# Recommender scoring: mean-bag embeddings, table lookups and a two-layer MLP

A Trainium2 kernel in raw Bass, and a series of changes to it. Each change is traced through the code, then its result is given.

The batch of 512 is split into phase A and phase B. In each phase, 80 chunks of 128 multi-hot rows are loaded by the sync queue, converted in place from int32 to fp32 by the vector engine, and multiplied into director and actor PSUM banks two chunks (a pair) at a time. Every conversion adds one to `x_float`, and the tensor queue waits on that count before each pair. Between pairs the tensor queue issues the small layer matmuls, and the scalar engine copies PSUM to SBUF. The vector engine divides by the bag counts, adds into `h1` and sums the scores. The kernel is raw, so explicit semaphores and the order within each queue order everything, and the vector queue and the tensor queue each wait on counts that the other produces.

## The reference

~~~python
import numpy as np
import jax
import jax.numpy as jnp
def _softmax(x, axis=-1):
    return jax.nn.softmax(x, axis=axis)
def _gelu(x):
    return jax.nn.gelu(x, approximate=True)
def _silu(x):
    return jax.nn.silu(x)
def _sigmoid(x):
    return jax.nn.sigmoid(x)
def _layernorm(x, axis=-1, eps=1e-05):
    m = jnp.mean(x, axis=axis, keepdims=True)
    v = jnp.var(x, axis=axis, keepdims=True)
    return (x - m) / jnp.sqrt(v + eps)
def _scatter_add(tgt, idx, src, axis=0):
    return tgt.at[idx].add(src)
def _segment_sum(src, seg, n):
    return jax.ops.segment_sum(src, seg, n)
kernel_name = 'mk_rec_standalone_d1_rec_r8_082f31'
def setup_inputs(seed: int=0):
    np.random.seed(seed)
    _w = jnp.asarray
    def _rec_inputs():
        import jax
        import jax.numpy as jnp
        _rk = jax.random.key(seed)
        r_x = jax.random.randint(jax.random.fold_in(_rk, 1), (512, 10246), 0, 2, jnp.int32)
        return r_x
    r_x = _rec_inputs()
    def _L0_rec_setup():
        import jax, jax.numpy as jnp
        import numpy as np
        B = 2048
        D = 32
        def _mean_bag(multi_hot_f, W):
            out = multi_hot_f @ W.T
            return out / jnp.sum(multi_hot_f, axis=1, keepdims=True)
        key = jax.random.key(seed)
        ks = jax.random.split(key, 16)
        s = 0.02
        inp = {'x': jax.random.randint(ks[0], (B, 10246), 0, 2, dtype=jnp.int64) if jax.config.jax_enable_x64 else jax.random.randint(ks[0], (B, 10246), 0, 2, dtype=jnp.int32), 'emb_rate': jax.random.normal(ks[1], (6, D), jnp.float32) * s, 'W_genre': jax.random.normal(ks[2], (D, 25), jnp.float32) * s, 'W_director': jax.random.normal(ks[3], (D, 2186), jnp.float32) * s, 'W_actor': jax.random.normal(ks[4], (D, 8030), jnp.float32) * s, 'emb_gender': jax.random.normal(ks[5], (2, D), jnp.float32) * s, 'emb_age': jax.random.normal(ks[6], (7, D), jnp.float32) * s, 'emb_occ': jax.random.normal(ks[7], (21, D), jnp.float32) * s, 'emb_area': jax.random.normal(ks[8], (3402, D), jnp.float32) * s, 'W1': jax.random.normal(ks[9], (64, 8 * D), jnp.float32) * s, 'b1': jnp.zeros((64,), jnp.float32), 'W2': jax.random.normal(ks[10], (64, 64), jnp.float32) * s, 'b2': jnp.zeros((64,), jnp.float32), 'Wout': jax.random.normal(ks[11], (1, 64), jnp.float32) * s, 'bout': jnp.zeros((1,), jnp.float32)}
        return inp
    _L0_rec_all = _L0_rec_setup()
    _L0_rec_in = {k: v for k, v in _L0_rec_all.items() if k in ('emb_rate', 'W_genre', 'W_director', 'W_actor', 'emb_gender', 'emb_age', 'emb_occ', 'emb_area', 'W1', 'b1', 'W2', 'b2', 'Wout', 'bout')}
    del _L0_rec_all
    return {'r_x': r_x, 'L0_rec_emb_rate': _L0_rec_in['emb_rate'], 'L0_rec_W_genre': _L0_rec_in['W_genre'], 'L0_rec_W_director': _L0_rec_in['W_director'], 'L0_rec_W_actor': _L0_rec_in['W_actor'], 'L0_rec_emb_gender': _L0_rec_in['emb_gender'], 'L0_rec_emb_age': _L0_rec_in['emb_age'], 'L0_rec_emb_occ': _L0_rec_in['emb_occ'], 'L0_rec_emb_area': _L0_rec_in['emb_area'], 'L0_rec_W1': _L0_rec_in['W1'], 'L0_rec_b1': _L0_rec_in['b1'], 'L0_rec_W2': _L0_rec_in['W2'], 'L0_rec_b2': _L0_rec_in['b2'], 'L0_rec_Wout': _L0_rec_in['Wout'], 'L0_rec_bout': _L0_rec_in['bout']}
def reference(r_x, L0_rec_emb_rate, L0_rec_W_genre, L0_rec_W_director, L0_rec_W_actor, L0_rec_emb_gender, L0_rec_emb_age, L0_rec_emb_occ, L0_rec_emb_area, L0_rec_W1, L0_rec_b1, L0_rec_W2, L0_rec_b2, L0_rec_Wout, L0_rec_bout):
    import jax
    import jax.numpy as jnp
    def _L0_rec_ref(x, emb_rate, W_genre, W_director, W_actor, emb_gender, emb_age, emb_occ, emb_area, W1, b1, W2, b2, Wout, bout):
        import jax, jax.numpy as jnp
        import numpy as np
        B = 2048
        D = 32
        def _mean_bag(multi_hot_f, W):
            out = multi_hot_f @ W.T
            return out / jnp.sum(multi_hot_f, axis=1, keepdims=True)
        rate_idx = x[:, 0]
        genre = x[:, 1:26].astype(jnp.float32)
        director = x[:, 26:2212].astype(jnp.float32)
        actor = x[:, 2212:10242].astype(jnp.float32)
        gender_idx = x[:, 10242]
        age_idx = x[:, 10243]
        occ_idx = x[:, 10244]
        area_idx = x[:, 10245]
        item_emb = jnp.concatenate([emb_rate[rate_idx], _mean_bag(genre, W_genre), _mean_bag(director, W_director), _mean_bag(actor, W_actor)], axis=1)
        user_emb = jnp.concatenate([emb_gender[gender_idx], emb_age[age_idx], emb_occ[occ_idx], emb_area[area_idx]], axis=1)
        h = jnp.concatenate([item_emb, user_emb], axis=1)
        h = jax.nn.relu(h @ W1.T + b1)
        h = jax.nn.relu(h @ W2.T + b2)
        return h @ Wout.T + bout
    y = _L0_rec_ref(r_x, L0_rec_emb_rate, L0_rec_W_genre, L0_rec_W_director, L0_rec_W_actor, L0_rec_emb_gender, L0_rec_emb_age, L0_rec_emb_occ, L0_rec_emb_area, L0_rec_W1, L0_rec_b1, L0_rec_W2, L0_rec_b2, L0_rec_Wout, L0_rec_bout)
    return y
_drawn_inputs = setup_inputs
def setup_inputs(seed=0):
    import zlib
    import numpy as np
    out = dict(_drawn_inputs(seed))
    spreads = {'L0_rec_b1': (0.0, 0.1), 'L0_rec_b2': (0.0, 0.1)}
    factors = {'L0_rec_emb_rate': 5.955,
     'L0_rec_W_genre': 8.0,
     'L0_rec_W_director': 176.995,
     'L0_rec_W_actor': 200.0,
     'L0_rec_emb_gender': 3.702,
     'L0_rec_emb_age': 4.55,
     'L0_rec_emb_occ': 7.127,
     'L0_rec_emb_area': 6.097}
    for name, (base, spread) in spreads.items():
        noise = np.random.default_rng([zlib.crc32(name.encode()), seed]).standard_normal(out[name].shape)
        drawn = base * np.exp(spread * noise) if base else spread * noise
        out[name] = jnp.asarray(drawn.astype(out[name].dtype))
    for name, factor in factors.items():
        out[name] = (out[name] * factor).astype(out[name].dtype)
    return out
~~~

## The kernel

This version passes the check below.

~~~python
import concourse.bass as bass
from concourse import mybir
from contextlib import ExitStack
P = 128
BATCH = 512
BLOCKS = BATCH // P
D = 32
HID = 64
BAG = D + 1
Z = HID + 1
GENRE, DIRECTOR, ACTOR = 25, 2186, 8030
AREA_ROWS = 3402
TABLES = (6, 2, 7, 21)
TROWS = sum(TABLES)
DIR_CHUNKS = DIRECTOR // P
DIR_REST = DIRECTOR - DIR_CHUNKS * P
ACT_CHUNKS = -(-ACTOR // P)
CHUNKS = 1 + DIR_CHUNKS + ACT_CHUNKS
STREAMED = CHUNKS - 1
GENRE_AT, TABLE_AT = 32, 64
PAIR = 2
assert STREAMED % PAIR == 0
A, B = 0, 1
PHASE_BLOCKS = (range(0, BLOCKS - 1), range(BLOCKS - 1, BLOCKS))
WIDTH = [len(b) * P for b in PHASE_BLOCKS]
FIRST = [b[0] * P for b in PHASE_BLOCKS]
X_AT = [BATCH, BATCH + STREAMED * WIDTH[A]]
X_COLS = BATCH + STREAMED * BATCH
SLOTS = 4
A_GROUP = 4
A_LOOPS = STREAMED // (A_GROUP * SLOTS)
A_BEFORE = 3
assert A_LOOPS * A_GROUP * SLOTS == STREAMED
B_LOADS = [16, 16, 16, 8, 8, 4, 4, 4, 2, 1, 1]
assert sum(B_LOADS) == STREAMED
B_STEP = 4
B_STEPS = [min(B_STEP, n) for n in B_LOADS for _ in range(0, n, B_STEP)]
COLS = {"idx": (0, 4), "tables": (4, 4 + P), "w1_area": (0, HID), "r_genre": (HID, HID + Z)}
PCOLS = max(b for _, b in COLS.values())
for _name, _n in (("w1_tables", HID), ("r_director", Z), ("r_actor", Z), ("w2", Z), ("wout", Z)):
    COLS[_name] = (PCOLS, PCOLS + _n)
    PCOLS += _n
def chunk_at(phase, c):
    return X_AT[phase] + (c - 1) * WIDTH[phase]
def build(nc, x_rows, area_index, weights, params, emb_area, out):
    fp32 = mybir.dt.float32
    int32 = mybir.dt.int32
    ALU = mybir.AluOpType
    ACT = mybir.ActivationFunctionType
    with ExitStack() as ctx:
        def sb(name, shape, dt=fp32):
            return ctx.enter_context(nc.sbuf_tensor(name, shape, dt))
        def sem(name):
            return ctx.enter_context(nc.semaphore(name))
        x = sb("x", [P, X_COLS], fp32)
        x_int = x[:, :].bitcast(int32)
        w = sb("w", [P, CHUNKS * BAG])
        par = sb("par", [P, PCOLS])
        ident = sb("ident", [P, P])
        area_raw = sb("area_raw", [P, BLOCKS], int32)
        area_clamped = sb("area_clamped", [P, BLOCKS])
        area_wrap = sb("area_wrap", [P, BLOCKS])
        area_row = sb("area_row", [P, BLOCKS], int32)
        area_emb = sb("area_emb", [P, BLOCKS * D])
        area_t = sb("area_t", [BAG, BATCH])
        clamped = sb("clamped", [P, BATCH])
        is_row = sb("is_row", [P, BATCH])
        onehot = sb("onehot", [P, BATCH])
        table_t = sb("table_t", [P, BATCH])
        genre_sum = sb("genre_sum", [BAG, BATCH])
        director_sum = sb("director_sum", [P, BATCH])
        actor_sum = sb("actor_sum", [P, BATCH])
        recip = sb("recip", [P, 3, BLOCKS])
        h1 = sb("h1", [P, BLOCKS, HID])
        h1_t = sb("h1_t", [Z, BATCH])
        scored = sb("scored", [P, BLOCKS, Z])
        y = sb("y", [P, BLOCKS])
        bank = [ctx.enter_context(nc.psum_tensor(name, [P, BATCH], fp32)) for name in (
            "ps_actor_a", "ps_actor_b", "ps_director_a", "ps_director_b", "ps_genre", "ps_table", "ps_area", "ps_user")]
        ps_actor = bank[0:2]
        ps_director = bank[2:4]
        ps_genre, ps_table, ps_area, ps_user = bank[4:8]
        def blocks_of(t):
            return t[:, :].rearrange("p (c n) -> p c n", c=BLOCKS)
        ps_z = [blocks_of(ps_table), blocks_of(ps_user)]
        ps_h1 = [ps_genre, ps_area]
        ps_h2 = [blocks_of(ps_director[A]), blocks_of(ps_actor[A])]
        ps_user = blocks_of(ps_user)
        def col(name, rows=slice(0, P)):
            a, b = COLS[name]
            return par[rows, a:b]
        area_index_in = sem("area_index_in")
        params_in = sem("params_in")
        weights_in = [sem(f"weights_in{i}") for i in range(3)]
        mixed_in = sem("mixed_in")
        a_in = [sem(f"a_in{s}") for s in range(SLOTS)]
        b_in = [sem(f"b_in{i}") for i in range(len(B_LOADS))]
        x_float = sem("x_float")
        zeroed = sem("zeroed")
        ident_zero = sem("ident_zero")
        ident_ready = sem("ident_ready")
        area_step = sem("area_step")
        area_gathered = sem("area_gathered")
        hot_step = sem("hot_step")
        onehot_ready = sem("onehot_ready")
        table_picked = sem("table_picked")
        table_copied = sem("table_copied")
        area_turned = sem("area_turned")
        area_copied = sem("area_copied")
        user_done = sem("user_done")
        user_copied = sem("user_copied")
        genre_done = sem("genre_done")
        genre_copied = sem("genre_copied")
        director_done = sem("director_done")
        director_copied = sem("director_copied")
        actor_done = sem("actor_done")
        actor_copied = sem("actor_copied")
        z_done = [sem(f"z_done{bag}") for bag in range(3)]
        recip_done = [sem(f"recip_done{bag}") for bag in range(3)]
        mean_added = [sem(f"mean_added{bag}") for bag in range(3)]
        h1_turned = sem("h1_turned")
        h1_copied = sem("h1_copied")
        h2_done = sem("h2_done")
        scores_summed = sem("scores_summed")
        out_done = sem("out_done")
        W_PARTS = [0, 1 + DIR_CHUNKS, 1 + DIR_CHUNKS + ACT_CHUNKS // 2, CHUNKS]
        block = ctx.enter_context(nc.Block())
        @block.sync
        def _(sync):
            sync.dma_start(x_int[:, 0:BATCH], x_rows[:, 0:BATCH]).then_inc(mixed_in, 16)
            n = A_GROUP * WIDTH[A]
            for s in range(SLOTS):
                at = chunk_at(A, 1 + A_GROUP * s)
                sync.dma_start(x_int[:, at:at + n], x_rows[:, at:at + n]).then_inc(a_in[s], 16)
            with sync.Fori(1, A_LOOPS) as k:
                for s in range(SLOTS):
                    sync.wait_ge(a_in[s], k * 16)
                    at = k * (SLOTS * n) + chunk_at(A, 1 + A_GROUP * s)
                    sync.dma_start(x_int[:, bass.ds(at, n)], x_rows[:, bass.ds(at, n)]).then_inc(a_in[s], 16)
            c = 1
            for i, chunks in enumerate(B_LOADS):
                if i < SLOTS:
                    sync.wait_ge(a_in[i], A_LOOPS * 16)
                at, n = chunk_at(B, c), chunks * WIDTH[B]
                sync.dma_start(x_int[:, at:at + n], x_rows[:, at:at + n]).then_inc(b_in[i], 16)
                c += chunks
            sync.wait_ge(scores_summed, BLOCKS)
            sync.dma_start(out, y[:, :]).then_inc(out_done, 16)
            sync.wait_ge(out_done, 16)
        @block.scalar
        def _(act):
            act.dma_start(area_raw[:, :], area_index).then_inc(area_index_in, 16)
            act.dma_start(par[:, :], params).then_inc(params_in, 16)
            for i in range(3):
                a, b = W_PARTS[i] * BAG, W_PARTS[i + 1] * BAG
                act.dma_start(w[:, a:b], weights[:, a:b]).then_inc(weights_in[i], 16)
            act.wait_ge(table_picked, 1)
            nc.scalar.copy(table_t[:, :], ps_table[:, :]).then_inc(table_copied, 1)
            act.wait_ge(genre_done, 1)
            nc.scalar.copy(genre_sum[:, :], ps_genre[0:BAG, :]).then_inc(genre_copied, 1)
            act.wait_ge(area_turned, 1)
            nc.scalar.copy(area_t[0:D, :], ps_area[0:D, :]).then_inc(area_copied, 1)
            act.wait_ge(zeroed, 4)
            for phase in (A, B):
                cs = slice(FIRST[phase], FIRST[phase] + WIDTH[phase])
                act.wait_ge(director_done, phase + 1)
                for half in (0, 64):
                    nc.scalar.copy(director_sum[half:half + BAG, cs], ps_director[phase][half:half + BAG, 0:WIDTH[phase]])\
                        .then_inc(director_copied, 1)
                if phase == B:
                    act.wait_ge(h1_turned, 1)
                    nc.scalar.activation(h1_t[0:HID, 0:WIDTH[A]], ps_h1[A][0:HID, 0:WIDTH[A]], ACT.Relu)\
                        .then_inc(h1_copied, 1)
                act.wait_ge(actor_done, phase + 1)
                for half in (0, 64) if phase == A else (64,):
                    nc.scalar.copy(actor_sum[half:half + BAG, cs], ps_actor[phase][half:half + BAG, 0:WIDTH[phase]])\
                        .then_inc(actor_copied, 1)
            act.wait_ge(h1_turned, 2)
            nc.scalar.activation(h1_t[0:HID, FIRST[B]:BATCH], ps_h1[B][0:HID, 0:WIDTH[B]], ACT.Relu)\
                .then_inc(h1_copied, 1)
        @block.gpsimd
        def _(pool):
            pool.memset(ident[:, :], 0.0).then_inc(ident_zero, 1)
            pool.wait_ge(ident_zero, 1)
            pool.affine_select(out=ident[:, :], in_=ident[:, :], compare_op=ALU.not_equal, fill=1.0,
                               base=0, pattern=[[-1, P]], channel_multiplier=1).then_inc(ident_ready, 1)
            pool.memset(director_sum[:, :], 0.0).then_inc(zeroed, 1)
            pool.wait_ge(zeroed, 1)
            pool.memset(actor_sum[:, :], 0.0).then_inc(zeroed, 1)
            pool.wait_ge(zeroed, 2)
            pool.memset(area_t[D:D + 1, :], 1.0).then_inc(zeroed, 1)
            pool.wait_ge(zeroed, 3)
            pool.memset(h1_t[HID:HID + 1, :], 1.0).then_inc(zeroed, 1)
            pool.wait_ge(area_step, 3)
            for c in range(BLOCKS):
                pool.indirect_dma_start(area_emb[:, c * D:(c + 1) * D], None, emb_area,
                                        bass.IndirectOffsetOnAxis(ap=area_row[:, c:c + 1], axis=0))\
                    .then_inc(area_gathered, 16)
        @block.vector
        def _(dve):
            dve.wait_ge(area_index_in, 16)
            nc.vector.tensor_scalar(area_clamped[:, :], area_raw[:, :], float(-AREA_ROWS),
                                    float(AREA_ROWS - 1), ALU.max, ALU.min).then_inc(area_step, 1)
            dve.wait_ge(area_step, 1)
            nc.vector.tensor_scalar(area_wrap[:, :], area_clamped[:, :], 0.0, float(AREA_ROWS),
                                    ALU.is_lt, ALU.mult).then_inc(area_step, 1)
            dve.wait_ge(area_step, 2)
            nc.vector.tensor_tensor(area_row[:, :], area_clamped[:, :], area_wrap[:, :],
                                    ALU.add).then_inc(area_step, 1)
            dve.wait_ge(mixed_in, 16)
            nc.vector.tensor_copy(x[:, 0:BATCH], x_int[:, 0:BATCH]).then_inc(x_float, 1)
            dve.wait_ge(params_in, 16)
            dve.wait_ge(x_float, 1)
            rows = slice(TABLE_AT, TABLE_AT + TROWS)
            nc.vector.tensor_scalar(clamped[rows, :], x[rows, 0:BATCH], par[rows, 0:1], par[rows, 1:2],
                                    ALU.max, ALU.min).then_inc(hot_step, 1)
            dve.wait_ge(hot_step, 1)
            nc.vector.tensor_scalar(is_row[rows, :], clamped[rows, :], par[rows, 2:3], None,
                                    ALU.is_equal).then_inc(hot_step, 1)
            dve.wait_ge(hot_step, 2)
            nc.vector.scalar_tensor_tensor(onehot[rows, :], clamped[rows, :], par[rows, 3:4], is_row[rows, :],
                                           ALU.is_equal, ALU.add).then_inc(onehot_ready, 1)
            def convert_a(first, end):
                with dve.Fori(first, end) as k:
                    for s in range(SLOTS):
                        dve.wait_ge(a_in[s], k * 16 + 16)
                        for j in range(0, A_GROUP, PAIR):
                            at = k * (SLOTS * A_GROUP * WIDTH[A]) + chunk_at(A, 1 + A_GROUP * s + j)
                            n = PAIR * WIDTH[A]
                            nc.vector.tensor_copy(x[:, bass.ds(at, n)], x_int[:, bass.ds(at, n)]).then_inc(x_float, 1)
            def convert_b(loads):
                for i in loads:
                    dve.wait_ge(b_in[i], 16)
                    first = 1 + sum(B_LOADS[:i])
                    for c in range(first, first + B_LOADS[i], B_STEP):
                        at, n = chunk_at(B, c), min(B_STEP, B_LOADS[i]) * WIDTH[B]
                        nc.vector.tensor_copy(x[:, at:at + n], x_int[:, at:at + n]).then_inc(x_float, 1)
            def add_mean(bag, blocks, ps):
                a, b = blocks[0], blocks[-1] + 1
                dve.wait_ge(z_done[bag], b)
                nc.vector.reciprocal(recip[:, bag, a:b], ps[:, a:b, HID]).then_inc(recip_done[bag], 1)
                dve.wait_ge(recip_done[bag], 1 if bag == 0 or a == 0 else 2)
                if bag:
                    dve.wait_ge(mean_added[bag - 1], b)
                else:
                    dve.wait_ge(user_copied, 1)
                for c in blocks:
                    nc.vector.scalar_tensor_tensor(h1[:, c, :], ps[:, c, 0:HID], recip[:, bag, c:c + 1],
                                                   h1[:, c, :], ALU.mult, ALU.add).then_inc(mean_added[bag], 1)
            def sum_scores(phase):
                dve.wait_ge(h2_done, phase + 1)
                for c in PHASE_BLOCKS[phase]:
                    nc.vector.scalar_tensor_tensor(scored[:, c, :], ps_h2[phase][:, c, 0:Z], 0.0, col("wout"),
                                                   ALU.max, ALU.mult, accum_out=y[:, c:c + 1]).then_inc(scores_summed, 1)
            convert_a(0, A_BEFORE)
            dve.wait_ge(user_done, 1)
            nc.vector.tensor_copy(h1[:, :, :], ps_user[:, :, 0:HID]).then_inc(user_copied, 1)
            add_mean(0, range(BLOCKS), ps_z[A])
            add_mean(1, PHASE_BLOCKS[A], ps_z[A])
            convert_a(A_BEFORE, A_LOOPS)
            convert_b(range(0, 1))
            add_mean(2, PHASE_BLOCKS[A], ps_z[A])
            convert_b(range(1, 2))
            add_mean(1, PHASE_BLOCKS[B], ps_z[B])
            convert_b(range(2, 3))
            sum_scores(A)
            convert_b(range(3, len(B_LOADS)))
            dve.wait_ge(actor_done, 2)
            dve.wait_ge(zeroed, 2)
            nc.vector.tensor_copy(actor_sum[0:BAG, FIRST[B]:BATCH], ps_actor[B][0:BAG, 0:WIDTH[B]])\
                .then_inc(actor_copied, 1)
            add_mean(2, PHASE_BLOCKS[B], ps_z[B])
            sum_scores(B)
        @block.tensor
        def _(pe):
            def mixed(rows):
                return w[rows, 0:BAG], x[rows, 0:BATCH]
            def bag_chunk(phase, c):
                half = 64 * (c % 2)
                director = c <= DIR_CHUNKS
                ps = (ps_director if director else ps_actor)[phase]
                first = c == 1 if director else c <= DIR_CHUNKS + PAIR
                last = c > DIR_CHUNKS - PAIR if director else c > CHUNKS - 1 - PAIR
                at = chunk_at(phase, c)
                done = nc.tensor.matmul(ps[half:half + BAG, 0:WIDTH[phase]], w[:, c * BAG:(c + 1) * BAG],
                                        x[:, at:at + WIDTH[phase]], start=first, stop=last)
                if c == DIR_CHUNKS:
                    done.then_inc(director_done, 1)
                if c == CHUNKS - 1:
                    done.then_inc(actor_done, 1)
            pe.wait_ge(weights_in[0], 16)
            pe.wait_ge(x_float, 1)
            wt, xt = mixed(slice(GENRE_AT, GENRE_AT + 32))
            nc.tensor.matmul(ps_genre[0:BAG, :], wt, xt, start=True, stop=True).then_inc(genre_done, 1)
            wt, xt = mixed(slice(0, 32))
            for phase in (A, B):
                nc.tensor.matmul(ps_director[phase][0:BAG, 0:WIDTH[phase]], wt,
                                 xt[:, FIRST[phase]:FIRST[phase] + WIDTH[phase]], start=True, stop=False)
            pe.wait_ge(onehot_ready, 1)
            pe.wait_ge(params_in, 16)
            rows = slice(TABLE_AT, TABLE_AT + TROWS)
            nc.tensor.matmul(ps_table[:, :], col("tables", rows), onehot[rows, :],
                             start=True, stop=True).then_inc(table_picked, 1)
            def turn_area():
                pe.wait_ge(area_gathered, 16 * BLOCKS)
                pe.wait_ge(ident_ready, 1)
                for c in range(BLOCKS):
                    last = nc.tensor.transpose(ps_area[0:D, c * P:(c + 1) * P],
                                               area_emb[:, c * D:(c + 1) * D], ident[:, :])
                last.then_inc(area_turned, 1)
            def user_layer_one():
                pe.wait_ge(area_copied, 1)
                pe.wait_ge(zeroed, 4)
                pe.wait_ge(table_copied, 1)
                for c in range(BLOCKS):
                    cs = slice(c * P, (c + 1) * P)
                    nc.tensor.matmul(ps_user[:, c, 0:HID], area_t[:, cs], col("w1_area", slice(0, BAG)),
                                     start=True, stop=False)
                    last = nc.tensor.matmul(ps_user[:, c, 0:HID], table_t[:, cs], col("w1_tables"),
                                            start=False, stop=True)
                last.then_inc(user_done, 1)
            def bag_layer_one(bag, blocks, ps, sums, rows, r):
                for c in blocks:
                    nc.tensor.matmul(ps[:, c, 0:Z], sums[rows, c * P:(c + 1) * P], col(r, rows),
                                     start=True, stop=True).then_inc(z_done[bag], 1)
            both = slice(0, 64 + BAG)
            def director_layer_one(phase):
                pe.wait_ge(director_copied, 2 * phase + 2)
                if phase == A:
                    pe.wait_ge(mean_added[0], BLOCKS)
                else:
                    pe.wait_ge(user_copied, 1)
                bag_layer_one(1, PHASE_BLOCKS[phase], ps_z[phase], director_sum, both, "r_director")
            def actor_layer_one(phase):
                pe.wait_ge(actor_copied, 2 * phase + 2)
                pe.wait_ge(mean_added[1], PHASE_BLOCKS[phase][-1] + 1)
                bag_layer_one(2, PHASE_BLOCKS[phase], ps_z[phase], actor_sum, both, "r_actor")
            def turn_layer_one(phase):
                for c in PHASE_BLOCKS[phase]:
                    pe.wait_ge(mean_added[2], c + 1)
                    at = c * P - FIRST[phase]
                    last = nc.tensor.transpose(ps_h1[phase][0:HID, at:at + P], h1[:, c, :], ident[:, :])
                last.then_inc(h1_turned, 1)
            def layer_two(phase):
                pe.wait_ge(h1_copied, phase + 1)
                for c in PHASE_BLOCKS[phase]:
                    last = nc.tensor.matmul(ps_h2[phase][:, c, 0:Z], h1_t[:, c * P:(c + 1) * P],
                                            col("w2", slice(0, Z)), start=True, stop=True)
                last.then_inc(h2_done, 1)
            for c in range(1, CHUNKS, PAIR):
                pe.wait_ge(x_float, 1 + (c + 1) // PAIR)
                for chunk in range(c, c + PAIR):
                    if chunk in W_PARTS[1:3]:
                        pe.wait_ge(weights_in[W_PARTS.index(chunk)], 16)
                    bag_chunk(A, chunk)
                if c // PAIR == 13:
                    turn_area()
                if c // PAIR == 17:
                    user_layer_one()
                    pe.wait_ge(genre_copied, 1)
                    bag_layer_one(0, range(BLOCKS), ps_z[A], genre_sum, slice(0, BAG), "r_genre")
                if c // PAIR == 21:
                    director_layer_one(A)
            step, ends = 0, []
            for n in B_STEPS:
                step += n
                ends.append(step)
            for c in range(1, CHUNKS, PAIR):
                behind = [i for i, end in enumerate(ends) if end >= c + PAIR - 1][0]
                pe.wait_ge(x_float, 1 + STREAMED // PAIR + behind + 1)
                for chunk in range(c, c + PAIR):
                    bag_chunk(B, chunk)
                if c // PAIR == 3:
                    actor_layer_one(A)
                if c // PAIR == 9:
                    turn_layer_one(A)
                if c // PAIR == 11:
                    director_layer_one(B)
                if c // PAIR == 15:
                    layer_two(A)
            actor_layer_one(B)
            turn_layer_one(B)
            layer_two(B)
def kernel(r_x, L0_rec_emb_rate, L0_rec_W_genre, L0_rec_W_director, L0_rec_W_actor, L0_rec_emb_gender,
           L0_rec_emb_age, L0_rec_emb_occ, L0_rec_emb_area, L0_rec_W1, L0_rec_b1, L0_rec_W2, L0_rec_b2,
           L0_rec_Wout, L0_rec_bout):
    import numpy as np
    import concourse.bacc as bacc
    from concourse import mybir
    from concourse.bass_utils import run_bass_kernel_spmd
    x = np.asarray(r_x)
    W1, W2 = np.asarray(L0_rec_W1), np.asarray(L0_rec_W2)
    xt = x.reshape(P, BLOCKS, x.shape[1]).transpose(2, 1, 0).reshape(x.shape[1], BATCH)
    d0, a0, u0 = 1 + GENRE, 1 + GENRE + DIRECTOR, 1 + GENRE + DIRECTOR + ACTOR
    rows = np.zeros((CHUNKS * P, BATCH), x.dtype)
    rows[0:DIR_REST] = xt[d0 + DIR_CHUNKS * P:a0]
    rows[GENRE_AT:GENRE_AT + GENRE] = xt[1:d0]
    at = TABLE_AT
    for n, source in zip(TABLES, (0, u0, u0 + 1, u0 + 2)):
        rows[at:at + n] = xt[source]
        at += n
    rows[P:P + DIR_CHUNKS * P] = xt[d0:d0 + DIR_CHUNKS * P]
    rows[P + DIR_CHUNKS * P:P + DIR_CHUNKS * P + ACTOR] = xt[a0:u0]
    rows = rows.reshape(CHUNKS, P, BATCH).transpose(1, 0, 2)
    x_rows = np.concatenate([rows[:, 0]] + [
        rows[:, 1:, FIRST[phase]:FIRST[phase] + WIDTH[phase]].reshape(P, STREAMED * WIDTH[phase])
        for phase in (A, B)], axis=1)
    wt = np.zeros((CHUNKS * P, BAG), W1.dtype)
    wt[:, D] = 1.0
    wd = np.asarray(L0_rec_W_director).T
    wt[0:DIR_REST, 0:D] = wd[DIR_CHUNKS * P:]
    wt[GENRE_AT:GENRE_AT + GENRE, 0:D] = np.asarray(L0_rec_W_genre).T
    wt[P:P + DIR_CHUNKS * P, 0:D] = wd[0:DIR_CHUNKS * P]
    wt[P + DIR_CHUNKS * P:P + DIR_CHUNKS * P + ACTOR, 0:D] = np.asarray(L0_rec_W_actor).T
    weights = np.ascontiguousarray(wt.reshape(CHUNKS, P, BAG).transpose(1, 0, 2)).reshape(P, CHUNKS * BAG)
    params = np.zeros((P, PCOLS), W1.dtype)
    def put(name, row, block):
        a = COLS[name][0]
        params[row:row + block.shape[0], a:a + block.shape[1]] = block
    tables = (L0_rec_emb_rate, L0_rec_emb_gender, L0_rec_emb_age, L0_rec_emb_occ)
    w1_at = (0, 4 * D, 5 * D, 6 * D)
    row = TABLE_AT
    for t, n in enumerate(TABLES):
        for j in range(n):
            params[row + j, 0:4] = (-n, n - 1, j, j - n)
        params[row:row + n, COLS["tables"][0] + t * D:COLS["tables"][0] + (t + 1) * D] = np.asarray(tables[t])
        put("w1_tables", t * D, W1[:, w1_at[t]:w1_at[t] + D].T)
        row += n
    put("w1_area", 0, W1[:, 7 * D:8 * D].T)
    put("w1_area", D, np.asarray(L0_rec_b1).reshape(1, HID))
    for name, block, halves in (("r_genre", 1, (0,)), ("r_director", 2, (0, 64)), ("r_actor", 3, (0, 64))):
        for half in halves:
            put(name, half, W1[:, block * D:(block + 1) * D].T)
            params[half + D, COLS[name][0] + HID] = 1.0
    put("w2", 0, W2.T)
    put("w2", HID, np.asarray(L0_rec_b2).reshape(1, HID))
    params[HID, COLS["w2"][1] - 1] = 1.0
    params[:, COLS["wout"][0]:COLS["wout"][1] - 1] = np.asarray(L0_rec_Wout)
    params[:, COLS["wout"][1] - 1] = np.asarray(L0_rec_bout)
    arrays = {
        "x_rows": x_rows,
        "area_index": np.ascontiguousarray(x[:, u0 + 3].reshape(P, BLOCKS)),
        "weights": weights,
        "params": params,
        "emb_area": np.ascontiguousarray(np.asarray(L0_rec_emb_area)),
    }
    nc = bacc.Bacc("TRN2", target_bir_lowering=False, num_devices=1)
    args = [nc.dram_tensor(name, a.shape, mybir.dt.from_np(a.dtype), kind="ExternalInput").ap()
            for name, a in arrays.items()]
    out = nc.dram_tensor("out", (P, BLOCKS), mybir.dt.float32, kind="ExternalOutput").ap()
    build(nc, *args, out)
    got = run_bass_kernel_spmd(nc, [arrays], core_ids=[0]).results[0]["out"]
    return got.reshape(BATCH, 1)
~~~

## The check

Each version is built for the chip and then run in the instruction-level simulator with its race detector on. The run must end, and the outputs must be finite and agree with the reference within bounds. A version can fail by a data race (a PSUM bank conflict among them), a semaphore race, a deadlock, NaN or inf, wrong values, a read of memory that it has not written, or a refusal by the build. The simulator fills memory that was never written with NaN and refuses most reads of bytes that still belong to an earlier tile.

## Change 1, to the kernel above

~~~diff
--- before.py
+++ after.py
@@ -31,15 +31,17 @@
 A_LOOPS = STREAMED // (A_GROUP * SLOTS)
 A_BEFORE = 3
 assert A_LOOPS * A_GROUP * SLOTS == STREAMED
-B_LOADS = [16, 16, 16, 8, 8, 4, 4, 4, 2, 1, 1]
+B_LOADS = [16, 16, 16, 16, 8, 4, 2, 2]
 assert sum(B_LOADS) == STREAMED
 B_STEP = 4
 B_STEPS = [min(B_STEP, n) for n in B_LOADS for _ in range(0, n, B_STEP)]
-COLS = {"idx": (0, 4), "tables": (4, 4 + P), "w1_area": (0, HID), "r_genre": (HID, HID + Z)}
-PCOLS = max(b for _, b in COLS.values())
-for _name, _n in (("w1_tables", HID), ("r_director", Z), ("r_actor", Z), ("w2", Z), ("wout", Z)):
-    COLS[_name] = (PCOLS, PCOLS + _n)
-    PCOLS += _n
+COLS = {}
+_at = 0
+for _name, _n in (("idx", 4), ("tables", P), ("w1_tables", HID), ("w1_area", HID), ("r_genre", Z),
+                  ("r_director", Z), ("r_actor", Z), ("w2", Z), ("wout", Z)):
+    COLS[_name] = (_at, _at + _n)
+    _at += _n
+PCOLS = _at
 def chunk_at(phase, c):
     return X_AT[phase] + (c - 1) * WIDTH[phase]
 def build(nc, x_rows, area_index, weights, params, emb_area, out):
@@ -258,13 +260,13 @@
             add_mean(0, range(BLOCKS), ps_z[A])
             add_mean(1, PHASE_BLOCKS[A], ps_z[A])
             convert_a(A_BEFORE, A_LOOPS)
-            convert_b(range(0, 1))
+            convert_b(range(0, 2))
             add_mean(2, PHASE_BLOCKS[A], ps_z[A])
-            convert_b(range(1, 2))
+            convert_b(range(2, 3))
             add_mean(1, PHASE_BLOCKS[B], ps_z[B])
-            convert_b(range(2, 3))
+            convert_b(range(3, 4))
             sum_scores(A)
-            convert_b(range(3, len(B_LOADS)))
+            convert_b(range(4, len(B_LOADS)))
             dve.wait_ge(actor_done, 2)
             dve.wait_ge(zeroed, 2)
             nc.vector.tensor_copy(actor_sum[0:BAG, FIRST[B]:BATCH], ps_actor[B][0:BAG, 0:WIDTH[B]])\
~~~

The change regroups the phase-B loads into eight entries, shifts the `convert_b` ranges between the mean and score steps, and gives every `COLS` entry columns of its own. Two things are to be checked: whether each `convert_b` range supplies the chunks the tensor queue must pass before the `z_done` or `h2_done` awaited next, and whether every `col` slice matches what `put` wrote into `params`.

After `convert_a(A_BEFORE, A_LOOPS)` `x_float` is 1 + 40 = 41, and a phase-B pair waits for 42 + `behind`. A load of 16 gives four steps. `convert_b(range(0, 2))` brings 49; pair 3 asks for 43, so `actor_layer_one(A)` raises `z_done[2]` to 3. `convert_b(range(2, 3))` brings 53; pair 11 asks for 47. Before it, pair 8 has issued chunk 17, which releases the fourth `director_copied`, and `turn_layer_one(A)` at pair 9 finds `mean_added[2]` at 3. So `z_done[1]` reaches 4. `convert_b(range(3, 4))` brings 57; `layer_two(A)` sits at pair 15, which asks for 49. The 21 steps end at 62, the number pair 39 asks for.

`COLS` now runs without overlap from `"idx"` at 0 to 4 up to `PCOLS` = 585. `put` and `col` both take their columns from it. The literal `params[row + j, 0:4]` and `par[rows, 0:1]` to `par[rows, 3:4]` still meet `"idx"`. `"w1_area"` and `"r_genre"` are written in rows 0 to 32 and read through `slice(0, BAG)`, so each slice holds exactly its own block.

Verdict: it passes the check.

Result: the version passed the check.

## Change 2, on top of change 1

~~~diff
--- before.py
+++ after.py
@@ -31,7 +31,7 @@
 A_LOOPS = STREAMED // (A_GROUP * SLOTS)
 A_BEFORE = 3
 assert A_LOOPS * A_GROUP * SLOTS == STREAMED
-B_LOADS = [16, 16, 16, 16, 8, 4, 2, 2]
+B_LOADS = [16, 16, 16, 8, 8, 4, 4, 4, 2, 2]
 assert sum(B_LOADS) == STREAMED
 B_STEP = 4
 B_STEPS = [min(B_STEP, n) for n in B_LOADS for _ in range(0, n, B_STEP)]
@@ -372,13 +372,12 @@
                 pe.wait_ge(x_float, 1 + STREAMED // PAIR + behind + 1)
                 for chunk in range(c, c + PAIR):
                     bag_chunk(B, chunk)
-                if c // PAIR == 3:
+                if c // PAIR == 10:
                     actor_layer_one(A)
-                if c // PAIR == 9:
+                if c // PAIR == 18:
                     turn_layer_one(A)
-                if c // PAIR == 11:
                     director_layer_one(B)
-                if c // PAIR == 15:
+                if c // PAIR == 26:
                     layer_two(A)
             actor_layer_one(B)
             turn_layer_one(B)
~~~

The change splits the phase-B loads into ten entries and moves the phase-A layer calls, with `director_layer_one(B)`, to later pairs of the tensor queue's second loop. Two things are to be checked: whether `convert_b(range(3, 4))` and earlier ranges convert every chunk needed before `layer_two(A)`, and whether `director_layer_one(B)` directly after `turn_layer_one(A)` has all its awaited semaphores reachable.

`B_STEPS` now holds nineteen steps of 4 and two of 2, and a phase-B pair waits for `x_float` at 42 + `behind`. `convert_b(range(0, 2))` makes eight steps, 41 + 8 = 49. Pair 10 needs chunk 22, `behind` 5, so 47, and `actor_layer_one(A)` is issued for `add_mean(2, PHASE_BLOCKS[A], ps_z[A])`. `convert_b(range(2, 3))` brings 53; pair 18 needs chunk 38, so 51. Load 3 is now 8 chunks, so `convert_b(range(3, 4))` adds two and brings 55. Pair 26 needs chunk 54, `behind` 13, which is 55 exactly. The last pair asks for 62 = 1 + 40 + 21.

At pair 18 `turn_layer_one(A)` waits for `mean_added[2]` up to 3, which the vector queue has added before it converts load 2. `director_layer_one(B)` then waits for `director_copied` at 4: chunk 17 of phase B goes out at pair 8, and the scalar queue copies both halves before its own wait on `h1_turned`. `user_copied` was added before `add_mean(0, range(BLOCKS), ps_z[A])`. All three awaited counts are therefore reachable.

Verdict: it passes the check.

Result: the version passed the check.

## Change 3, on top of change 1

~~~diff
--- before.py
+++ after.py
@@ -31,7 +31,7 @@
 A_LOOPS = STREAMED // (A_GROUP * SLOTS)
 A_BEFORE = 3
 assert A_LOOPS * A_GROUP * SLOTS == STREAMED
-B_LOADS = [16, 16, 16, 16, 8, 4, 2, 2]
+B_LOADS = [16, 16, 16, 8, 8, 4, 4, 4, 2, 1, 1]
 assert sum(B_LOADS) == STREAMED
 B_STEP = 4
 B_STEPS = [min(B_STEP, n) for n in B_LOADS for _ in range(0, n, B_STEP)]
@@ -260,13 +260,13 @@
             add_mean(0, range(BLOCKS), ps_z[A])
             add_mean(1, PHASE_BLOCKS[A], ps_z[A])
             convert_a(A_BEFORE, A_LOOPS)
-            convert_b(range(0, 2))
+            convert_b(range(0, 1))
             add_mean(2, PHASE_BLOCKS[A], ps_z[A])
+            convert_b(range(1, 2))
+            add_mean(1, PHASE_BLOCKS[B], ps_z[B])
             convert_b(range(2, 3))
-            add_mean(1, PHASE_BLOCKS[B], ps_z[B])
-            convert_b(range(3, 4))
             sum_scores(A)
-            convert_b(range(4, len(B_LOADS)))
+            convert_b(range(3, len(B_LOADS)))
             dve.wait_ge(actor_done, 2)
             dve.wait_ge(zeroed, 2)
             nc.vector.tensor_copy(actor_sum[0:BAG, FIRST[B]:BATCH], ps_actor[B][0:BAG, 0:WIDTH[B]])\
~~~

The change returns `B_LOADS` to eleven entries ending in two single chunks and moves the mean and score steps to earlier points among the `convert_b` calls. Two things are to be checked: whether the chunks converted before `add_mean(2, PHASE_BLOCKS[A])` reach the pair that issues `actor_layer_one(A)`, and whether the `x_float` counts derived from `B_STEPS` cover both chunks of the last pair.

`convert_b(range(0, 1))` handles one load of 16 in four steps, which takes `x_float` from 41 to 45. `actor_layer_one(A)` follows pair 3, whose chunks 7 and 8 lie in the second step, so that pair waits for 42 + 1 = 43. `mean_added[1]` is already 3, and the scalar queue's two phase-A actor copies follow `actor_done` at 1, so `z_done[2]` reaches 3. The next steps hold by the same count: 49 after load 1 against 47 at pair 11 for `director_layer_one(B)`, and 53 after load 2 against 49 at pair 15 for `layer_two(A)`.

`B_STEPS` has nineteen entries of 4, then 2, 1, 1, so `ends` closes with 76, 78, 79, 80. For the last pair `c` is 79 and the test `end >= c + PAIR - 1` asks for 80. It skips 79 and picks index 21, so the wait is 42 + 21 = 63. `convert_b` adds one per single-chunk load, and the total is 1 + 40 + 22 = 63. Chunks 79 and 80 are both converted by then.

Verdict: it passes the check.

Result: the version passed the check.

## Change 4, on top of change 3

~~~diff
--- before.py
+++ after.py
@@ -21,7 +21,7 @@
 PAIR = 2
 assert STREAMED % PAIR == 0
 A, B = 0, 1
-PHASE_BLOCKS = (range(0, BLOCKS - 1), range(BLOCKS - 1, BLOCKS))
+PHASE_BLOCKS = (range(0, BLOCKS // 2), range(BLOCKS // 2, BLOCKS))
 WIDTH = [len(b) * P for b in PHASE_BLOCKS]
 FIRST = [b[0] * P for b in PHASE_BLOCKS]
 X_AT = [BATCH, BATCH + STREAMED * WIDTH[A]]
@@ -31,9 +31,9 @@
 A_LOOPS = STREAMED // (A_GROUP * SLOTS)
 A_BEFORE = 3
 assert A_LOOPS * A_GROUP * SLOTS == STREAMED
-B_LOADS = [16, 16, 16, 8, 8, 4, 4, 4, 2, 1, 1]
+B_LOADS = [8, 8, 8, 8, 8, 8, 8, 8, 4, 4, 2, 2, 2, 2]
 assert sum(B_LOADS) == STREAMED
-B_STEP = 4
+B_STEP = 2
 B_STEPS = [min(B_STEP, n) for n in B_LOADS for _ in range(0, n, B_STEP)]
 COLS = {}
 _at = 0
~~~

The change splits the batch into two blocks per phase, cuts `B_LOADS` into fourteen loads of at most 8 chunks and lowers `B_STEP` to 2. Two things are to be checked: whether the semaphore counts and column ranges derived from `PHASE_BLOCKS` agree across all queues, and whether the chunks converted before `add_mean(1, PHASE_BLOCKS[B])` carry the tensor queue through `director_layer_one(B)`.

`PHASE_BLOCKS` now holds blocks 0, 1 and 2, 3, so `WIDTH` is 256 for both and `FIRST` is 0 and 256. `director_layer_one` and `actor_layer_one` add 2 per phase, and `add_mean` waits for `blocks[-1] + 1`, 2 and then 4. `x_rows`, `X_AT`, the copies and `h1_t` take their columns from the same `WIDTH` and `FIRST`, so the counts and ranges agree.

With `B_STEP` at 2 every step is one pair, so pair p waits for `x_float` at 42 + p. `convert_b(range(0, 1))` covers 8 chunks in four steps and brings 45, just enough for `actor_layer_one(A)` at pair 3. `convert_b(range(1, 2))` brings 49, and `add_mean(1, PHASE_BLOCKS[B], ps_z[B])` then waits for `z_done[1]` at 4, where it stands at 2. The missing two come from `director_layer_one(B)` after pair 11, which needs 53.

The tensor queue passes pair 7 with 49 and stops at pair 8, which asks for 50. The next conversion stands behind the vector queue's own wait, so neither moves. `sum_scores(A)` is short too, 53 against 57 at pair 15, but comes later.

Verdict: it deadlocks.

Result: the version deadlocked.

~~~text
DeadlockException: Deadlock detected!
simulate(): machine quiescent with 46 timeline(s) still parked — deadlock:
  core 0 I-119: parked on SemWait { wait: SyncWait { sync_type: semaphore, id: 156, ant_name: Some("scores_summed"), wait_mode: sem_ge_imm, wait_value: Some(4), wait_reg: None }, receive_overhead_ns: 0 }
  core 0 I-142: parked on SemWait { wait: SyncWait { sync_type: semaphore, id: 140, ant_name: Some("director_done"), wait_mode: sem_ge_imm, wait_value: Some(2), wait_reg: None }, receive_overhead_ns: 8 }
  core 0 I-143: parked on DeviceAcquire { device: Engine { engine: Activation, component: WAIT_STAGE }, role: OTHER, parts: DeviceParts { mask: 65535, mode: 0 } }
  core 0 I-145: parked on DeviceAcquire { device: Engine { engine: Activation, component: WAIT_STAGE }, role: OTHER, parts: DeviceParts { mask: 65535, mode: 0 } }
[cut]
~~~

## Change 5, on top of change 2

~~~diff
--- before.py
+++ after.py
@@ -31,7 +31,7 @@
 A_LOOPS = STREAMED // (A_GROUP * SLOTS)
 A_BEFORE = 3
 assert A_LOOPS * A_GROUP * SLOTS == STREAMED
-B_LOADS = [16, 16, 16, 8, 8, 4, 4, 4, 2, 2]
+B_LOADS = [16, 16, 16, 16, 8, 4, 2, 2]
 assert sum(B_LOADS) == STREAMED
 B_STEP = 4
 B_STEPS = [min(B_STEP, n) for n in B_LOADS for _ in range(0, n, B_STEP)]
@@ -361,7 +361,7 @@
                     user_layer_one()
                     pe.wait_ge(genre_copied, 1)
                     bag_layer_one(0, range(BLOCKS), ps_z[A], genre_sum, slice(0, BAG), "r_genre")
-                if c // PAIR == 21:
+                if c // PAIR == 25:
                     director_layer_one(A)
             step, ends = 0, []
             for n in B_STEPS:
~~~

The change regroups the phase-B loads into eight entries and moves `director_layer_one(A)` from pair 21 to pair 25 of the phase-A loop. Two things are to be checked: whether `convert_a(0, A_BEFORE)` converts every chunk the tensor queue needs before the `z_done[1]` awaited by `add_mean(1, PHASE_BLOCKS[A])`, and whether `convert_b(range(3, 4))` and earlier ranges carry it through `layer_two(A)`.

`convert_a(0, A_BEFORE)` runs three trips of four slots with two copies each, 24 increments, so `x_float` stands at 25 with chunks 1 to 48 converted. A phase-A pair p waits for `1 + (c + 1) // PAIR`, which is p + 2. The `user_layer_one()` and genre matmuls at pair 17 need 19, so `add_mean(0, range(BLOCKS), ps_z[A])` finishes. The vector queue then enters `add_mean(1, PHASE_BLOCKS[A], ps_z[A])` and waits for `z_done[1]` at 3.

Those three increments come from `director_layer_one(A)`, now issued after pair 25. The tensor queue passes pair 23 with 25 and stops at pair 24, where `c` is 49 and the wait asks for 26. The twenty-sixth increment belongs to `convert_a(A_BEFORE, A_LOOPS)`, which stands behind the mean on the vector queue. `z_done[1]` stays at 0 and `x_float` at 25.

The phase-B loads would suffice: 49 against 47 at pair 10, 53 against 51 at pair 18, and 57 after `convert_b(range(3, 4))` against 55 at pair 26. The two queues never get that far; each waits for the other.

Verdict: it deadlocks.

Result: the version deadlocked.

~~~text
DeadlockException: Deadlock detected!
simulate(): machine quiescent with 13 timeline(s) still parked — deadlock:
  Core 0: DVE waits for PE, PE waits for DVE.
  The program has branches, so an instruction said to be still to come may never run.
  Core 0: DVE is stuck at I-272 (Reciprocal, kernel.py:243): z_done1 (Sem139) is 0 and must be >= 3. PE I-520 (Matmult, kernel.py:326) would add 1, but comes 6 instructions after I-512, where PE is stuck; 3 more instructions would add to it.
  Core 0: PE is stuck at I-512 (EventSemaphore, just before kernel.py:287): x_float (Sem118) is 25 and must be >= 26. DVE I-288 (TensorCopy, kernel.py:232) would add 1, but comes 9 in
~~~

## Change 6, on top of change 2

~~~diff
--- before.py
+++ after.py
@@ -260,13 +260,13 @@
             add_mean(0, range(BLOCKS), ps_z[A])
             add_mean(1, PHASE_BLOCKS[A], ps_z[A])
             convert_a(A_BEFORE, A_LOOPS)
-            convert_b(range(0, 2))
+            convert_b(range(0, 1))
             add_mean(2, PHASE_BLOCKS[A], ps_z[A])
+            convert_b(range(1, 2))
+            add_mean(1, PHASE_BLOCKS[B], ps_z[B])
             convert_b(range(2, 3))
-            add_mean(1, PHASE_BLOCKS[B], ps_z[B])
-            convert_b(range(3, 4))
             sum_scores(A)
-            convert_b(range(4, len(B_LOADS)))
+            convert_b(range(3, len(B_LOADS)))
             dve.wait_ge(actor_done, 2)
             dve.wait_ge(zeroed, 2)
             nc.vector.tensor_copy(actor_sum[0:BAG, FIRST[B]:BATCH], ps_actor[B][0:BAG, 0:WIDTH[B]])\
~~~

The change places the phase-A mean, phase-B director mean and phase-A score steps after fewer `convert_b` loads, leaving the tensor queue's order as it is. Two things are to be checked: whether `convert_b(range(0, 1))` supplies enough `x_float` for the tensor queue to issue `actor_layer_one(A)`, and whether the loads converted before `sum_scores(A)` let it reach `layer_two(A)`.

`convert_b(range(0, 1))` converts one load of 16 in four steps, so `x_float` goes from 41 to 45 and chunks 1 to 16 of phase B are ready. The vector queue next enters `add_mean(2, PHASE_BLOCKS[A], ps_z[A])` and waits for `z_done[2]` at 3. Its only source for these is `actor_layer_one(A)`, which the tensor queue issues after pair 10. Pair 7 needs chunk 16 and 45, so it passes. Pair 8 needs chunk 18, `behind` 4, so it waits for 46. That increment belongs to `convert_b(range(1, 2))`, which follows the mean on the vector queue. `z_done[2]` stays at 0, `x_float` stays at 45, and the circle is closed.

Before `sum_scores(A)` the vector queue converts loads 0 to 2, twelve steps, 41 + 12 = 53. `layer_two(A)` follows pair 26, which needs chunk 54 and 55, so that place is short as well. So is `add_mean(1, PHASE_BLOCKS[B], ps_z[B])`, with 49 against 51 at pair 18. Both stand later on the vector queue, so the wait on `z_done[2]` is met first and the kernel never ends.

Verdict: it deadlocks.

Result: the version deadlocked.

~~~text
DeadlockException: Deadlock detected!
simulate(): machine quiescent with 35 timeline(s) still parked — deadlock:
  core 0 I-115: parked on SemWait { wait: SyncWait { sync_type: semaphore, id: 152, ant_name: Some("scores_summed"), wait_mode: sem_ge_imm, wait_value: Some(4), wait_reg: None }, receive_overhead_ns: 0 }
  core 0 I-138: parked on SemWait { wait: SyncWait { sync_type: semaphore, id: 136, ant_name: Some("director_done"), wait_mode: sem_ge_imm, wait_value: Some(2), wait_reg: None }, receive_overhead_ns: 8 }
  core 0 I-139: parked on DeviceAcquire { device: Engine { engine: Activation, component: WAIT_STAGE }, role: OTHER, parts: DeviceParts { mask: 65535, mode: 0 } }
  core 0 I-141: parked on DeviceAcquire { device: Engine { engine: Activation, component: WAIT_STAGE }, role: OTHER, parts: DeviceParts { mask: 65535, mode: 0 } }
[cut]
~~~
